# A change to a kernel

A Trainium2 kernel in Tile. Each change is traced through the code before it is run; then its result is given, and at the end why.

## The inputs

The reference program's inputs, by name, type and shape:

~~~text
x: float32 [2, 56, 56, 256]
L0_conv_wq: float32 [256, 256]
L0_conv_bq: float32 [256]
L0_conv_wk: float32 [256, 256]
L0_conv_bk: float32 [256]
L0_conv_wv: float32 [256, 256]
L0_conv_bv: float32 [256]
L0_conv_rpb: float32 [8, 13, 13]
L1_attn_wq_w: float32 [256, 256]
L1_attn_wq_b: float32 [256]
L1_attn_wk_w: float32 [256, 256]
L1_attn_wk_b: float32 [256]
L1_attn_wv_w: float32 [256, 256]
L1_attn_wv_b: float32 [256]
L1_attn_wo_w: float32 [256, 256]
L1_attn_wo_b: float32 [256]
L1_attn_wg_w: float32 [1, 1024]
L1_attn_wg_b: float32 [1]
L1_attn_kv_norm_scale: float32 [1, 8, 1, 32, 32]
L1_attn_qk_norm_scale: float32 [1, 8, 1]
L1_ffn_gate_w: float32 [256, 8]
L1_ffn_gate_b: float32 [8]
L1_ffn_W1: float32 [8, 256, 512]
L1_ffn_b1: float32 [8, 512]
L1_ffn_W2: float32 [8, 512, 256]
L1_ffn_b2: float32 [8, 256]
~~~

## The kernel

This version passes the check below. Parts that the changes do not touch are left out, as marked.

~~~python
import math
from contextlib import ExitStack
from itertools import chain
import numpy as np
import concourse.bacc as bacc
import concourse.bass as bass
import concourse.tile as tile
from concourse import mybir
from concourse._compat import with_exitstack
from concourse.bass_utils import run_bass_kernel_spmd
from concourse.masks import make_identity
F32 = mybir.dt.float32
I32 = mybir.dt.int32
# ... lines 14 to 16 left out
AX = mybir.AxisListType
PSUM = bass.MemoryType.PSUM
DRAM = bass.MemoryType.DRAM
P = 128
NB = 2
IMG = 56
L = IMG * IMG
C = 256
NG = 2
HD = 32
NH = 8
WIN = 7
QT = 8
QN = QT * QT
FT = QT + WIN - 1
KR = FT // 2
KN = KR * FT
NT = IMG // QT
VC = NH * (HD + 1)
SAFE = 60.0
TT = 112
BLK = 448
BT = BLK // NB
NST = L // BT
NTI = BLK // TT
CH = 8
NCH = TT // CH
NE, FF = 8, 512
NF = FF // P
GN_EPS = 1e-5
# ... lines 47 to 49 left out
MASKED = 1e30
LOWEST = -3e38
SL = 256
RG = NB * L + SL
NX = (2 * NB * L - NE) // SL + NE
TOK, CWC = C, C + 1
ROW = C + 16
def sure(s):
    return max(0, -((NE * (SL - 1) - 2 * BLK * (s + 1)) // SL))
def most(s):
    return 2 * BLK * (s + 1) // SL
def window_start(i):
    half = WIN // 2
    return max(i - half, 0) + (IMG - i - half - 1 if i + half >= IMG else 0)
def frame(i):
    return min(max(i * QT - WIN // 2, 0), IMG - FT)
def edge(i, n):
    return 0 if i == 0 else 2 if i == n - 1 else 1
def constants():
    c = {}
    c["gavg"] = np.kron(np.eye(P // 8), np.full((8, 8), 1 / 8)).astype(np.float32)
    ind = np.zeros((P, NG, NB, 16), np.float32)
    for g in range(NG):
        for b in range(NB):
            for p in range(P):
                ind[p, g, b, b * NH + g * 4 + p // HD] = 1
# ... lines 76 to 86 left out
    c["cand"] = np.ascontiguousarray(np.broadcast_to(cand.astype(np.float32), (P, cand.size)))
    empty = np.zeros((P, ROW), np.float32)
    empty[:, TOK] = (NB * L + np.arange(P)).astype(np.int32).view(np.float32)
    c["empty"] = empty
    tok = np.zeros((TT, NST, NTI), np.int32)
    for s in range(NST):
        for i in range(NTI):
            b, j = divmod(i, NTI // NB)
            tok[:, s, i] = b * L + s * BT + j * TT + t
    c["tok"] = tok.reshape(TT, -1)
    c["fill"] = (np.arange(2)[None, :] * P + np.arange(P)[:, None]).astype(np.float32)
    return c
def spread_rpb(rpb):
    keys = np.full((3, 3, KN, NH // 2, 2, 2, QN), -MASKED, np.float32)
    queries = np.full((3, 3, QN, NH, FT * FT), -MASKED, np.float32)
    starts = (0, 1, NT - 1)
    q = np.arange(QT)
    for er, i in enumerate(starts):
        for ec, j in enumerate(starts):
            at = np.full((NH, FT, FT, QT, QT), -MASKED, np.float32)
            for a in q:
                qr = i * QT + a
                r0 = window_start(qr)
                for b in q:
                    qc = j * QT + b
                    c0 = window_start(qc)
                    at[
                        :, r0 - frame(i) : r0 - frame(i) + WIN, c0 - frame(j) : c0 - frame(j) + WIN, a, b
                    ] = rpb[:, r0 - qr + WIN - 1 : r0 - qr + 2 * WIN - 1, c0 - qc + WIN - 1 : c0 - qc + 2 * WIN - 1]
            at = at.reshape(NH, FT * FT, QN)
            queries[er, ec] = at.transpose(2, 0, 1)
            keys[er, ec] = at.reshape(NH // 2, 2, 2, KN, QN).transpose(3, 0, 2, 1, 4)
    return keys.reshape(9, KN, -1), queries.reshape(9, QN, -1)
@with_exitstack
def hybrid_kernel(ctx: ExitStack, tc: tile.TileContext, t: dict, out: bass.AP):
# ... lines 122 to 128 stand in the diff
    ident = const.tile([P, P], F32, name="ident")
    make_identity(nc, ident)
    def load(pool, name, shape, src, eng=None, dt=F32):
        dst = pool.tile(shape, dt, name=name)
        (eng or nc.sync).dma_start(out=dst, in_=src)
# ... lines 134 to 300 stand in the diff
        const, "bo1", [TT, C], t["L1_attn_wo_b"].unsqueeze(0).to_broadcast([TT, C])
    )
    ind = load(const, "ind", [P, NG, NB, 16], t["ind"].rearrange("p (g b m) -> p g b m", g=NG, b=NB))
    rep = load(const, "rep", [16, NG, NB, P], t["rep"].rearrange("m (g b p) -> m g b p", g=NG, b=NB))
    cmask = load(const, "cmask", [TT, NCH], t["cmask"])
    lower = load(const, "lower", [TT, NE, NE], t["lower"].rearrange("p (a b) -> p a b", a=NE))
    s_sb = load(
        const,
        "s_sb",
        [P, NG, HD],
        t["L1_attn_kv_norm_scale"].rearrange("o (g h) n d e -> (o h n d) g e", g=NG),
    )
    wg_sb = const.tile([P, HD], F32, name="wg_sb")
    for h in range(4):
        nc.sync.dma_start(
            out=wg_sb[h * HD : (h + 1) * HD, :],
            in_=t["L1_attn_wg_w"].rearrange("o (d e) -> (o d) e", d=HD),
        )
    qks = const.tile([NB * NH, 1], F32, name="qks")
    for b in range(NB):
        nc.sync.dma_start(
            out=qks[b * NH : (b + 1) * NH, :],
            in_=t["L1_attn_qk_norm_scale"].rearrange("o h n -> (o h) n"),
        )
    wgb = load(const, "wgb", [NB * NH, 1], t["L1_attn_wg_b"].unsqueeze(0).to_broadcast([NB * NH, 1]))
    gw = load(const, "gw", [P, NG, NE], t["L1_ffn_gate_w"].rearrange("(k p) e -> p k e", p=P))
    gb = load(const, "gb", [TT, NE], t["L1_ffn_gate_b"].unsqueeze(0).to_broadcast([TT, NE]))
    b2 = load(const, "b2", [NE, C], t["L1_ffn_b2"])
    before = load(const, "before", [TT, TT], t["before"])
    cand = load(const, "cand", [P, 8 * NE + NX + NE], t["cand"])
    c_row, c_exp, c_num, c_num1 = (
        cand[:, i * 2 * NE : (i + 1) * 2 * NE].rearrange("p (e i) -> p e i", e=NE) for i in range(4)
    )
    c_pos, c_e = cand[:, 8 * NE : 8 * NE + NX], cand[:, 8 * NE + NX :]
    empty = load(const, "empty", [P, ROW], t["empty"])
    tok = load(const, "tok", [TT, NST * NTI], t["tok"], dt=I32)
    fill = load(const, "fill", [P, 2], t["fill"])
    every = const.tile([TT, P], F32, name="every")
    nc.gpsimd.memset(every, 1.0)
    one8 = const.tile([P, NE], F32, name="one8")
    nc.gpsimd.memset(one8, 1.0)
    l_row = const.tile([P, NX], F32, name="l_row")
    nc.vector.memset(l_row, float(NE * RG))
    l_exp = const.tile([P, NX], F32, name="l_exp")
    nc.vector.memset(l_exp, 0.0)
    for u in range(SL // P):
        nc.gpsimd.dma_start(out=xs_d[NE * RG + u * P : NE * RG + (u + 1) * P, :], in_=empty)
    sbd = const.tile([P, NG, 4, HD], F32, name="sbd")
    wbd = const.tile([P, NG, 4, HD], F32, name="wbd")
    nc.gpsimd.memset(sbd, 0.0)
    nc.gpsimd.memset(wbd, 0.0)
    for h in range(4):
        rows = slice(h * HD, (h + 1) * HD)
        nc.gpsimd.tensor_copy(sbd[rows, :, h, :], s_sb[rows])
        nc.gpsimd.tensor_tensor(
            wbd[rows, :, h, :],
            s_sb[rows],
            wg_sb[rows].unsqueeze(1).to_broadcast([HD, NG, HD]),
            ALU.mult,
# ... lines 360 to 398 stand in the diff
        xo = pool.tile([P, C], F32, tag="xo", name="xo")
        nc.vector.tensor_tensor(
            xo.rearrange("p (h d) -> p h d", h=NH),
            po[:, :, :HD],
            den.unsqueeze(2).to_broadcast([P, NH, HD]),
            ALU.mult,
# ... lines 405 to 493 stand in the diff
                    g, h = divmod(hh, 4)
                    hp = slice(h * HD, (h + 1) * HD)
                    bias = p2.tile([QN, FT * FT], F32, tag="bias", name="bias")
                    nc.sync.dma_start(
                        out=bias, in_=t["rpb_q"][kind, :, hh * FT * FT : (hh + 1) * FT * FT]
                    )
                    for b in range(NB):
                        ps = ps_s.tile([QN, FT * FT], F32, tag="ps", name="ps")
                        for k in range(2):
                            nc.tensor.matmul(
                                ps[:, k * KN : (k + 1) * KN],
                                lhsT=qb[hp, g, h % 2, b, :],
                                rhs=keys(i, j, k, b, hp, g),
                                start=True,
                                stop=True,
                            )
                        sc = p2.tile([QN, FT * FT], F32, tag="sc", name="sc")
                        nc.vector.tensor_tensor(sc, ps, bias, ALU.add)
                        high = p2.tile([QN, 1], F32, tag="high", name="high")
                        nc.vector.tensor_reduce(high, sc, AX.X, ALU.max, negate=True)
                        nc.scalar.activation(sc, sc, AF.Exp, bias=high)
                        for k in range(2):
                            pt = ps_t.tile([P, QN], F32, tag="pt", name="pt")
                            nc.tensor.transpose(
                                pt[:KN], sc[:, k * KN : (k + 1) * KN], ident[:QN, :QN]
                            )
                            pT = p2.tile([P, QN], F32, tag=f"pT{k}", name="pT")
                            nc.vector.tensor_copy(pT[:KN], pt[:KN])
                            nc.tensor.matmul(
                                po[b * QN : (b + 1) * QN, hh, :],
                                lhsT=pT[:KN],
                                rhs=vw[:KN, b, k, hh * (HD + 1) : (hh + 1) * (HD + 1)],
                                start=k == 0,
                                stop=k == 1,
                            )
                finish(p2, i, j, po, xq)
    l0.close()
    with (
        tc.tile_pool(name="l1", bufs=1) as p1,
        tc.tile_pool(name="l2", bufs=2) as p2,
        tc.tile_pool(name="l_mm", bufs=2, space=PSUM) as ps_m,
        tc.tile_pool(name="l_pu", bufs=2, space=PSUM) as ps_u,
        tc.tile_pool(name="l_acc", bufs=1, space=PSUM) as ps_a,
        tc.tile_pool(name="l_h", bufs=2, space=PSUM) as ps_h,
    ):
        NHB = NB * NH
# ... lines 540 to 552 left out
        for n in range(NG):
            qh = p1.tile([P, 4, BLK], F32, name=f"qh{n}")
            nc.gpsimd.memset(qh, 0.0)
            qhs.append(qh)
        def norm_T(x, tag, pool, xn=None):
            st = p2.tile([TT, NTI, 6], F32, tag="lst", name="lst")
            mv = p2.tile([TT, NTI, 2], F32, tag="lmv", name="lmv")
            for i in range(NTI):
                nc.vector.bn_stats(st[:, i, :], x[:, i, :])
                nc.vector.bn_aggr(mv[:, i, :], st[:, i, :])
            rs = p2.tile([TT, NTI], F32, tag="lrs", name="lrs")
            nc.vector.tensor_scalar_add(rs, mv[:, :, 1], LN_EPS)
            nc.scalar.activation(rs, rs, AF.Sqrt)
            nc.vector.reciprocal(rs, rs)
            xT = pool.tile([P, NG, BLK], F32, tag=tag, name=tag)
            if xn is None:
                xn = p1.tile([TT, NTI, C], F32, tag="xn", name="xn")
            yield
            for i in range(NTI):
                nc.vector.tensor_scalar(
                    xn[:, i, :C],
                    x[:, i, :],
                    mv[:, i, 0:1],
                    rs[:, i : i + 1],
                    ALU.subtract,
                    ALU.mult,
                )
            for g in range(NG):
                pt = ps_m.tile([P, NTI, TT], F32, tag="mm", name="pt_x")
                for i in range(NTI):
                    nc.tensor.transpose(
                        pt[:, i, :], xn[:, i, g * P : (g + 1) * P], ident[:TT, :TT]
                    )
                nc.scalar.copy(xT[:, g, :], pt.rearrange("p i t -> p (i t)"))
                yield
            return xT
        def before_pairs(s):
            nonlocal m_prev, s_prev, g_prev
            x = p2.tile([TT, NTI, C], F32, tag="x", name="x_acc")
# ... lines 592 to 598 left out
            yield
            xT = yield from norm_T(x, "xT_a", p1)
            nc.gpsimd.tensor_tensor(
                x, x, bo1.unsqueeze(1).to_broadcast([TT, NTI, C]), ALU.add
            )
            q, k, v = (
                p2.tile([P, NG, BLK], F32, tag=n, name=n) for n in ("q", "k", "v")
            )
            pd = p1.tile([P, 4, NG, BLK], F32, tag="pd", name="pd")
            for w, bias, o in ((wk1, bk1, k), (wv1, bv1, v), (wq1, bq1, q)):
                for g in range(NG):
                    ps = ps_m.tile([P, BLK], F32, tag="mm", name="p_qkv")
                    for kk in range(NG):
                        nc.tensor.matmul(
                            ps,
                            lhsT=w[:, kk, g * P : (g + 1) * P],
                            rhs=xT[:, kk, :],
# ... lines 616 to 618 left out
                    bg = bias[:, g : g + 1]
                    nc.scalar.activation(o[:, g, :], ps, AF.Identity, bias=bg)
                    if o is q:
                        nc.vector.scalar_tensor_tensor(
                            pd[:, 0, g, :], ps, bg, k[:, g, :], ALU.add, ALU.mult
                        )
                    else:
                        nc.scalar.activation(
                            pd[:, 1 if o is k else 2, g, :], ps, AF.Square, bias=bg
                        )
                    yield
            for g in range(NG):
                ps = ps_m.tile([P, BLK], F32, tag="mm", name="p_u")
                nc.tensor.matmul(
                    ps,
# ... lines 634 to 638 left out
                nc.vector.tensor_tensor(pd[:, 3, g, :], ps, k[:, g, :], ALU.mult)
                yield
            ps = ps_m.tile([P, BT], F32, tag="mm", name="p_sum")
            at = 0
            for g in range(NG):
                for b in range(NB):
                    for n in range(4):
                        nc.tensor.matmul(
                            ps[n * HD : n * HD + NHB, :],
                            lhsT=ind[:, g, b, :],
                            rhs=pd[:, n, g, b * BT : (b + 1) * BT],
                            start=at == 0,
                            stop=at == NB * NG - 1,
                        )
                    at += 1
            row = [NHB, BT]
            def part(n):
                return ps[n * HD : n * HD + NHB, :]
            sim = p1.tile(row, F32, tag="sim", name="sim")
            nc.vector.tensor_scalar_mul(sim, part(0), qks)
            rk = p1.tile(row, F32, tag="rk", name="rk")
            rv = p1.tile(row, F32, tag="rv", name="rv")
            nc.scalar.activation(rk, part(1), AF.Sqrt)
            nc.scalar.activation(rv, part(2), AF.Sqrt)
            nc.vector.tensor_scalar_max(rk, rk, NORM_MIN)
            nc.vector.scalar_tensor_tensor(rk, rv, NORM_MIN, rk, ALU.max, ALU.mult)
            nc.vector.reciprocal(rk, rk)
            gl = p2.tile(row, F32, tag="gl", name="gl")
            nc.vector.tensor_tensor(gl, part(3), rk, ALU.mult)
            yield
# ... lines 669 to 673 left out
            em = p1.tile([NHB, 2, BT], F32, tag="em", name="em")
            nc.vector.tensor_sub(em[:, 0, :], m[:, :BT], m[:, 1:])
            nc.vector.tensor_sub(em[:, 1, :], sim, m[:, 1:])
            nc.scalar.activation(em, em, AF.Exp)
            yield
            nc.vector.tensor_scalar(gl, gl, wgb, 0.0, ALU.add, ALU.max)
# ... lines 680 to 682 left out
            nc.vector.tensor_tensor_scan(
                gs, ones, gl, g_prev[:, BT - 1 : BT], ALU.mult, ALU.add
            )
            g_prev = gs
            yield
            ss = p2.tile(row, F32, tag="s", name="ss")
            nc.vector.tensor_tensor_scan(
                ss, em[:, 0, :], em[:, 1, :], s_prev[:, BT - 1 : BT], ALU.mult, ALU.add
            )
            m_prev, s_prev = m, ss
            yield
            w = p1.tile(row, F32, tag="w", name="w")
            nc.vector.tensor_scalar_add(w, ss, EPS)
            nc.vector.reciprocal(w, w)
            nc.vector.tensor_mul(w, w, em[:, 1, :])
            cf = p2.tile(row, F32, tag="cf", name="cf")
            nc.scalar.activation(cf, w, AF.Exp, scale=-1.0)
            yield
            gd = p1.tile(row, F32, tag="gd", name="gd")
            nc.vector.tensor_scalar_add(gd, gs, EPS)
            nc.vector.reciprocal(gd, gd)
            nc.vector.tensor_mul(gl, gl, rk)
            yield
            nc.vector.tensor_scalar_add(cf, cf, 1.0)
            nc.vector.reciprocal(cf, cf)
            nc.vector.tensor_mul(cf, cf, w)
            nc.vector.scalar_tensor_tensor(cf, cf, 1.0, gd, ALU.add, ALU.mult)
            yield
            ready[s] = x, q, k, v, gl, cf
        def attention(s):
            x, q, k, v, gl, cf = ready.pop(s)
            def spread(row, g):
                ps = ps_m.tile([P, BLK], F32, tag="mm", name="p_rep")
                for b in range(NB):
                    nc.tensor.matmul(
                        ps[:, b * BT : (b + 1) * BT],
# ... lines 719 to 723 left out
                return ps
            for g in range(NG):
                vg, kg, qg, qh = v[:, g, :], k[:, g, :], q[:, g, :], qhs[g]
                for h in range(4):
                    hp = slice(h * HD, (h + 1) * HD)
                    nc.scalar.copy(qh[hp, h, :], qg[hp])
                nc.vector.tensor_tensor(vg, spread(gl, g), vg, ALU.mult)
                pt = ps_m.tile([TT, NTI, P], F32, tag="mm", name="p_vt")
                for i in range(NTI):
                    nc.tensor.transpose(pt[:, i, :], vg[:, i * TT : (i + 1) * TT], ident)
                vt = p1.tile([TT, NTI, P], F32, tag="vt", name="vt")
                nc.scalar.copy(vt, pt)
                yield
                pt = ps_m.tile([TT, NTI, P], F32, tag="mm", name="p_kt")
                for i in range(NTI):
                    nc.tensor.transpose(pt[:, i, :], kg[:, i * TT : (i + 1) * TT], ident)
                km = p1.tile([TT, NTI, 4, NCH, HD], F32, tag="km", name="km")
                for c in range(NCH):
# ... lines 742 to 747 left out
                    if c % 3 == 2:
                        yield
                own = p1.tile([P, BLK], F32, tag="own", name="own")
                def pairs(n, m0, m):
                    half = n // 2
                    qc, vc, kc, oc = (
                        a.rearrange("p (c t) -> p c t", t=n) for a in (qg, vg, kg, own)
                    )
                    nc_ = BLK // n
                    shape = [P, nc_, half, half]
                    qv = p2.tile([P, BLK // n * half * half], F32, tag=f"qv{n}", name="qv")
                    qv4 = qv.rearrange("p (c t s) -> p c t s", t=half, s=half)
                    nc.gpsimd.tensor_tensor(
                        qv4,
                        qc[:, :, half:].unsqueeze(3).to_broadcast(shape),
                        vc[:, :, :half].unsqueeze(2).to_broadcast(shape),
                        ALU.mult,
                    )
                    step = max(1, nc_ * half * half // BLK)
                    cs = nc_ // step
                    for j in range(step):
                        w = cs * half * half
                        pu = ps_u.tile([P, BLK], F32, tag="pu", name="pu")
# ... lines 771 to 777 left out
                        nc.vector.tensor_tensor(
                            qv4[:, j * cs : (j + 1) * cs],
                            pu[:, :w].rearrange("p (c t s) -> p c t s", t=half, s=half),
                            kc[:, j * cs : (j + 1) * cs, :half]
                            .unsqueeze(2)
                            .to_broadcast([P, cs, half, half]),
                            ALU.mult,
                        )
                        yield
                    if half == 1:
                        add = qv.rearrange("p (c t) -> p c t", t=1)
                    else:
                        add = p1.tile([P, nc_, half], F32, tag="add", name="add")
                        nc.vector.tensor_reduce(add, qv4, AX.X, ALU.add)
                    nc.vector.tensor_add(oc[:, :, half:], oc[:, :, half:], add)
                    yield
                qv = p1.tile([P, BLK], F32, tag="qv1", name="qv")
                nc.gpsimd.tensor_tensor(qv, qg, vg, ALU.mult)
                pu = ps_u.tile([P, BLK], F32, tag="pu", name="pu")
# ... lines 797 to 803 left out
                nc.vector.tensor_tensor(own, pu, kg, ALU.mult)
                yield
                for n in (2, 4, 8):
                    yield from pairs(n, n // 2, n // 2)
                far = ps_a.tile([P, BLK], F32, tag="far", name="far")
                near = ps_a.tile([P, 4, TT], F32, tag="near", name="near")
                for i in range(NTI):
                    b = i // (NTI // NB)
                    pz = ps_m.tile([P, NCH, HD], F32, tag="mm", name="p_z")
                    for h in range(4):
                        hp = slice(h * HD, (h + 1) * HD)
# ... lines 815 to 855 left out
                    for h in range(4):
                        hp = slice(h * HD, (h + 1) * HD)
                        cols = slice(i * TT + CH, (i + 1) * TT)
# ... lines 859 to 868 left out
            for i in range(NTI):
                ps = ps_m.tile([TT, C], F32, tag="mm", name="p_out")
# ... lines 871 to 881 left out
        def route(s, x):
            nonlocal n_prev, c_prev, at_prev
            xs = p2.tile([TT, NTI, ROW], F32, tag="xs", name="xs")
            nc.gpsimd.memset(xs[:, :, CWC + NE :], 0.0)
            xT = yield from norm_T(x, "xT_f", p1, xs)
# ... lines 887 to 953 left out
            slot = p2.tile([TT, NTI, NE], F32, tag="slot", name="slot")
# ... lines 955 to 961 left out
            rows = p2.tile([TT, 2, NTI], F32, tag="rows", name="rows")
# ... lines 963 to 989 left out
            for i in range(NTI):
                ps = ps_m.tile([TT, C], F32, tag="mm", name="p_b2")
# ... lines 992 to 1001 left out
        def listed(s):
# ... lines 1003 to 1021 left out
            if hi > lo:
                at = p2.tile([P, NE], F32, tag="at", name="at")
# ... lines 1024 to 1028 left out
                some = p1.tile(small, F32, tag="some", name="some")
# ... lines 1030 to 1047 left out
                wide = [P, hi - lo, 2 * NE]
# ... lines 1049 to 1056 left out
                add = p1.tile([P, hi - lo], F32, tag="add", name="add")
# ... lines 1058 to 1097 left out
        def expert(j, xg, wj):
# ... lines 1099 to 1108 left out
            xT = p2.tile([P, NG, SL], F32, tag="xT_g", name="xT_g")
# ... lines 1110 to 1171 left out
        def together(main, *others):
            going = [[gen, n, 0] for gen, n in others]
# ... lines 1174 to 1184 left out
        for s in range(NST):
# ... lines 1186 to 1189 left out
            if tiles:
                turns = len(tiles) * (1 + NF + SL // P)
# ... lines 1192 to 1198 left out
        tiles = range(sure(NST - 2), sure(NST - 1))
        for _ in experts(tiles, numbers(tiles[0], tiles[-1] + 1)):
# ... lines 1201 to 1221 left out
        tiles = range(sure(NST - 1), NX)
        for _ in experts(tiles, numbers(tiles[0], NX)):
# ... lines 1224 to 1274 left out
~~~

## The check

Each version is built for the chip and then run in the instruction-level simulator with its race detector on. The run must end, and the outputs must be finite and agree with the reference within bounds. A version can fail by a data race, a semaphore race, a deadlock, NaN or inf, wrong values, a read of memory that it has not written, or a refusal by the build. The simulator fills memory that was never written with NaN and refuses most reads of bytes that still belong to an earlier tile. Tile gives a tile its slot at its first write; tiles of one tag take their slots in the order in which the code first writes them, while other ready work may be reordered; a deadlock over slots is found when the kernel is built.

## Change 1, to the kernel above

~~~diff
--- before.py
+++ after.py
@@ -122,7 +122,7 @@
     nc = tc.nc
     const = ctx.enter_context(tc.tile_pool(name="const", bufs=1))
     dram = ctx.enter_context(tc.tile_pool(name="dram", bufs=1, space=DRAM))
-    q_d = dram.tile([NB, C, L], F32, name="q_d")
+    q_d = [dram.tile([NB, C, BLK], F32, name=f"q_d{i}") for i in range(NT)]
     v_d = dram.tile([NB, IMG, IMG, VC], F32, name="v_d")
     x1_d = dram.tile([NB, IMG, IMG, C], F32, name="x1_d")
     xs_d = dram.tile([NE * RG + SL, ROW], F32, name="xs_d")
@@ -134,167 +134,6 @@
         return dst
     def load_wT(pool, name):
         return load(pool, name, [P, NG, C], t[name].rearrange("(k p) o -> p k o", p=P))
-    l0 = ExitStack()
-    kp = l0.enter_context(tc.tile_pool(name="l0_k", bufs=1))
-    kc = kp.tile([P, NG, NB, NT, IMG * FT], F32, name="kc")
-    top = kp.tile([P, 3, NG, NB * (L // BLK)], F32, name="top")
-    nc.vector.memset(top, 0.0)
-    with (
-        tc.tile_pool(name="gn", bufs=1) as gp,
-        tc.tile_pool(name="gn_ev", bufs=3) as ev,
-        tc.tile_pool(name="gn_ps", bufs=4, space=PSUM) as pp,
-        tc.tile_pool(name="gn_ps1", bufs=1, space=PSUM) as pp1,
-    ):
-        xT = gp.tile([P, NB, NG, L], F32, name="xT")
-        for b in range(NB):
-            for g in range(NG):
-                (nc.sync if g == 0 else nc.scalar).dma_start(
-                    out=xT[:, b, g, :], in_=t["xT"][b, g * P : (g + 1) * P, :]
-                )
-        gavg = load(gp, "gavg", [P, P], t["gavg"])
-        wq, wk, wv = (load_wT(gp, f"L0_w{n}T") for n in "qkv")
-        bq = load(gp, "bq", [P, NG], t["L0_bqP"])
-        bk = load(gp, "bk", [P, NG], t["L0_bkP"])
-        bv = load(gp, "bv", [TT, C], t["L0_conv_bv"].unsqueeze(0).to_broadcast([TT, C]))
-        values = []
-        for n in range(3):
-            o = gp.tile([TT, BLK // TT, NH, HD + 1], F32, name=f"values{n}")
-            nc.gpsimd.memset(o, 1.0)
-            values.append(o)
-        nst = L // BLK
-        st = gp.tile([P, NB * NG, nst, 6], F32, name="st")
-        mv = gp.tile([P, NB * NG, 2], F32, name="mv")
-        for b in range(NB):
-            for g in range(NG):
-                for i in range(nst):
-                    nc.vector.bn_stats(
-                        st[:, b * NG + g, i, :], xT[:, b, g, i * BLK : (i + 1) * BLK]
-                    )
-                nc.vector.bn_aggr(
-                    mv[:, b * NG + g, :],
-                    st[:, b * NG + g].rearrange("p i s -> p (i s)"),
-                )
-        nbg = NB * NG
-        chm = gp.tile([P, nbg], F32, name="chm")
-        nc.vector.tensor_copy(chm, mv[:, :, 0])
-        pm = pp1.tile([P, nbg], F32, name="pm")
-        nc.tensor.matmul(pm, lhsT=gavg, rhs=chm, start=True, stop=True)
-        gm = gp.tile([P, nbg], F32, name="gm")
-        nc.vector.tensor_copy(gm, pm)
-        dm = gp.tile([P, nbg], F32, name="dm")
-        nc.vector.tensor_sub(dm, chm, gm)
-        nc.vector.tensor_mul(dm, dm, dm)
-        nc.vector.tensor_add(dm, dm, mv[:, :, 1])
-        pv = pp1.tile([P, nbg], F32, name="pv")
-        nc.tensor.matmul(pv, lhsT=gavg, rhs=dm, start=True, stop=True)
-        gr = gp.tile([P, nbg], F32, name="gr")
-        nc.vector.tensor_scalar_add(gr, pv, GN_EPS)
-        nc.scalar.activation(gr, gr, AF.Sqrt)
-        nc.vector.reciprocal(gr, gr)
-        for b in range(NB):
-            for i in range(nst):
-                cols = slice(i * BLK, (i + 1) * BLK)
-                for g in range(NG):
-                    j = b * NG + g
-                    nc.vector.tensor_scalar(
-                        xT[:, b, g, cols],
-                        xT[:, b, g, cols],
-                        gm[:, j : j + 1],
-                        gr[:, j : j + 1],
-                        ALU.subtract,
-                        ALU.mult,
-                    )
-                for w, bias, what in ((wq, bq, "q"), (wk, bk, "k")):
-                    for g in range(NG):
-                        ps = pp.tile([P, BLK], F32, tag="pj", name=f"p{what}")
-                        for k in range(NG):
-                            nc.tensor.matmul(
-                                ps,
-                                lhsT=w[:, k, g * P : (g + 1) * P],
-                                rhs=xT[:, b, k, cols],
-                                start=k == 0,
-                                stop=k == NG - 1,
-                            )
-                        at = b * nst + i
-                        if what == "q":
-                            o = ev.tile([P, BLK], F32, tag="evq", name="evq")
-                            nc.vector.tensor_scalar(
-                                o.rearrange("p (q r c) -> p r q c", q=NT, r=QT),
-                                ps.rearrange("p (r q c) -> p r q c", q=NT, r=QT),
-                                bias[:, g : g + 1],
-                                1.0 / math.sqrt(HD),
-                                ALU.add,
-                                ALU.mult,
-                            )
-                            nc.sync.dma_start(
-                                out=q_d[b, g * P : (g + 1) * P, cols], in_=o
-                            )
-                            nc.vector.tensor_reduce(
-                                top[:, 0, g, at : at + 1], o, AX.X, ALU.max, apply_absolute_value=True
-                            )
-                            continue
-                        kv = kc[:, g, b, :, i * QT * FT : (i + 1) * QT * FT].rearrange(
-                            "p q (r c) -> p q r c", c=FT
-                        )
-                        pk = ps.rearrange("p (r c) -> p r c", c=IMG)
-                        for j in range(NT):
-                            f = frame(j)
-                            nc.scalar.activation(
-                                kv[:, j], pk[:, :, f : f + FT], AF.Identity, bias=bias[:, g : g + 1]
-                            )
-                        nc.vector.tensor_reduce(
-                            top[:, 1, g, at : at + 1], ps, AX.X, ALU.max, apply_absolute_value=True
-                        )
-                o = values[(b * nst + i) % len(values)]
-                for j in range(BLK // TT):
-                    ps = pp.tile([TT, C], F32, tag="pj", name="pvv")
-                    tok = slice(i * BLK + j * TT, i * BLK + (j + 1) * TT)
-                    for k in range(NG):
-                        nc.tensor.matmul(
-                            ps,
-                            lhsT=xT[:, b, k, tok],
-                            rhs=wv[:, k, :],
-                            start=k == 0,
-                            stop=k == NG - 1,
-                        )
-                    nc.vector.tensor_tensor(
-                        o[:, j, :, :HD],
-                        ps.rearrange("p (h d) -> p h d", h=NH),
-                        bv.rearrange("p (h d) -> p h d", h=NH),
-                        ALU.add,
-                    )
-                nc.sync.dma_start(
-                    out=v_d[b]
-                    .rearrange("r c e -> (r c) e")[cols]
-                    .rearrange("(j p) e -> p j e", p=TT),
-                    in_=o.rearrange("p j h d -> p j (h d)"),
-                )
-        nc.vector.tensor_reduce(
-            top[:NH, 2, 0, 0:1],
-            load(gp, "rp", [NH, (2 * WIN - 1) ** 2], t["L0_conv_rpb"].rearrange("h r c -> h (r c)")),
-            AX.X,
-            ALU.max,
-            apply_absolute_value=True,
-        )
-        tops = gp.tile([P, 3, NG], F32, name="tops")
-        nc.vector.tensor_reduce(tops, top, AX.X, ALU.max)
-        bka = gp.tile([P, NG], F32, name="bka")
-        nc.vector.tensor_reduce(bka, bk.unsqueeze(2), AX.X, ALU.max, apply_absolute_value=True)
-        nc.vector.tensor_add(tops[:, 1, :], tops[:, 1, :], bka)
-        nc.vector.tensor_mul(tops[:, 0, :], tops[:, 0, :], tops[:, 1, :])
-        pf = pp1.tile([1, 3, P], F32, name="pf")
-        for n, of in enumerate((tops[:, 0, 0:1], tops[:, 0, 1:2], tops[:, 2, 0:1])):
-            nc.tensor.matmul(pf[:, n, :], lhsT=of, rhs=ident, start=True, stop=True)
-        qk = gp.tile([1, NH], F32, name="qk")
-        nc.vector.tensor_reduce(
-            qk, pf[:, :NG, :].rearrange("o g (h d) -> o (g h) d", d=HD), AX.X, ALU.add
-        )
-        mx = gp.tile([1, 2], F32, name="mx")
-        nc.vector.tensor_reduce(mx[:, 0:1], qk, AX.X, ALU.max)
-        nc.vector.tensor_reduce(mx[:, 1:2], pf[:, NG, :], AX.X, ALU.max)
-        nc.vector.tensor_add(mx[:, 0:1], mx[:, 0:1], mx[:, 1:2])
-        safe = kp.tile([1, 1], I32, name="safe")
-        nc.vector.tensor_single_scalar(safe, mx[:, 0:1], SAFE, ALU.is_lt)
     wq1, wk1, wv1, wo1 = (load_wT(const, f"L1_w{n}T") for n in "qkvo")
     bq1, bk1, bv1 = (load(const, f"b{n}1", [P, NG], t[f"L1_b{n}P"]) for n in "qkv")
     bo1 = load(
@@ -360,39 +199,41 @@
         )
     ones = const.tile([NB * NH, BT], F32, name="ones")
     nc.gpsimd.memset(ones, 1.0)
-    qp = l0.enter_context(tc.tile_pool(name="l0_q", bufs=1))
+    l0 = ExitStack()
+    kp = l0.enter_context(tc.tile_pool(name="l0", bufs=1))
+    kc = kp.tile([P, NG, NB, NT, IMG * FT], F32, name="kc")
     qbs = []
     for n in range(2):
-        qb = qp.tile([P, NG, 2, NB, BLK], F32, name=f"qb{n}")
+        qb = kp.tile([P, NG, 2, NB, BLK], F32, name=f"qb{n}")
         nc.gpsimd.memset(qb, 0.0)
         qbs.append(qb)
-    def tile_rows(pool):
-        for i in range(NT):
-            qb = qbs[i % 2]
-            for g in range(NG):
-                for h in range(4):
-                    hp = slice(h * HD, (h + 1) * HD)
-                    nc.sync.dma_start(
-                        out=qb[hp, g, h % 2],
-                        in_=q_d[:, g * P + h * HD : g * P + (h + 1) * HD, i * BLK : (i + 1) * BLK].rearrange(
-                            "b p l -> p b l"
-                        ),
-                    )
-            for j in range(NT):
-                vw = pool.tile([P, NB, 2, VC], F32, tag="vw", name="vw")
-                xq = pool.tile([P, C], F32, tag="xq", name="xq")
-                for b in range(NB):
-                    for k in range(2):
-                        r = frame(i) + k * KR
-                        nc.sync.dma_start(
-                            out=vw[:KN, b, k, :],
-                            in_=v_d[b, r : r + KR, frame(j) : frame(j) + FT, :],
-                        )
-                    nc.sync.dma_start(
-                        out=xq[b * QN : (b + 1) * QN, :],
-                        in_=t["x"][b, i * QT : (i + 1) * QT, j * QT : (j + 1) * QT, :],
-                    )
-                yield i, j, qb[:, :, :, :, j * QN : (j + 1) * QN], vw, xq
+    top = kp.tile([P, 3, NG, NB * NT], F32, name="top")
+    nc.vector.memset(top, 0.0)
+    safe = kp.tile([1, 1], I32, name="safe")
+    def tile_loads(pool, i, j):
+        vw = pool.tile([P, NB, 2, VC], F32, tag="vw", name="vw")
+        xq = pool.tile([P, C], F32, tag="xq", name="xq")
+        for b in range(NB):
+            for k in range(2):
+                r = frame(i) + k * KR
+                nc.sync.dma_start(
+                    out=vw[:KN, b, k, :],
+                    in_=v_d[b, r : r + KR, frame(j) : frame(j) + FT, :],
+                )
+            nc.sync.dma_start(
+                out=xq[b * QN : (b + 1) * QN, :],
+                in_=t["x"][b, i * QT : (i + 1) * QT, j * QT : (j + 1) * QT, :],
+            )
+        return vw, xq
+    def q_loads(i):
+        qb = qbs[i % 2]
+        for g in range(NG):
+            for h in range(4):
+                hp = slice(h * HD, (h + 1) * HD)
+                nc.sync.dma_start(
+                    out=qb[hp, g, h % 2],
+                    in_=q_d[i][:, g * P + h * HD : g * P + (h + 1) * HD, :].rearrange("b p l -> p b l"),
+                )
     def finish(pool, i, j, po, xq):
         den = pool.tile([P, NH], F32, tag="den", name="den")
         nc.vector.reciprocal(den, po[:, :, HD])
@@ -405,89 +246,259 @@
         )
         nc.gpsimd.tensor_tensor(xo, xo, xq, ALU.add)
         for b in range(NB):
-            nc.sync.dma_start(
+            nc.gpsimd.dma_start(
                 out=x1_d[b, i * QT : (i + 1) * QT, j * QT : (j + 1) * QT, :],
                 in_=xo[b * QN : (b + 1) * QN, :],
             )
     def keys(i, j, k, b, rows, g):
         at = (frame(i) + k * KR) * FT
         return kc[rows, g, b, j, at : at + KN]
+    with (
+        tc.tile_pool(name="na1", bufs=1) as p1,
+        tc.tile_pool(name="na2", bufs=2) as p2,
+        tc.tile_pool(name="na3", bufs=3) as p3,
+        tc.tile_pool(name="na_pj", bufs=2, space=PSUM) as ps_p,
+        tc.tile_pool(name="na_sc", bufs=2, space=PSUM) as ps_s,
+        tc.tile_pool(name="na_po", bufs=2, space=PSUM) as ps_o,
+    ):
+        nbg = NB * NG
+        st = p1.tile([P, nbg, NT, 6], F32, name="st")
+        mv = p1.tile([P, nbg, 2], F32, name="mv")
+        def strip(i):
+            xs = p2.tile([P, NB, NG, BLK], F32, tag="xs", name="xs")
+            for b in range(NB):
+                for g in range(NG):
+                    (nc.sync if g == 0 else nc.scalar).dma_start(
+                        out=xs[:, b, g, :],
+                        in_=t["xT"][b, g * P : (g + 1) * P, i * BLK : (i + 1) * BLK],
+                    )
+            return xs
+        kept = {}
+        for i in (*range(2, NT), 0, 1):
+            kept[i] = strip(i)
+            for b in range(NB):
+                for g in range(NG):
+                    nc.vector.bn_stats(st[:, b * NG + g, i, :], kept[i][:, b, g, :])
+        gavg = load(p1, "gavg", [P, P], t["gavg"])
+        wq, wk, wv = (load_wT(p1, f"L0_w{n}T") for n in "qkv")
+        bq = load(p1, "bq", [P, NG], t["L0_bqP"])
+        bk = load(p1, "bk", [P, NG], t["L0_bkP"])
+        bv = load(p1, "bv", [TT, C], t["L0_conv_bv"].unsqueeze(0).to_broadcast([TT, C]))
+        values = []
+        for n in range(2):
+            o = p1.tile([TT, 2, NH, HD + 1], F32, name=f"values{n}")
+            nc.gpsimd.memset(o, 1.0)
+            values.append(o)
+        for j in range(nbg):
+            nc.vector.bn_aggr(mv[:, j, :], st[:, j].rearrange("p i s -> p (i s)"))
+        chm = p1.tile([P, nbg], F32, name="chm")
+        nc.vector.tensor_copy(chm, mv[:, :, 0])
+        pm = ps_p.tile([P, nbg], F32, tag="pj", name="pm")
+        nc.tensor.matmul(pm, lhsT=gavg, rhs=chm, start=True, stop=True)
+        gm = p1.tile([P, nbg], F32, name="gm")
+        nc.vector.tensor_copy(gm, pm)
+        dm = p1.tile([P, nbg], F32, name="dm")
+        nc.vector.tensor_sub(dm, chm, gm)
+        nc.vector.tensor_mul(dm, dm, dm)
+        nc.vector.tensor_add(dm, dm, mv[:, :, 1])
+        pv = ps_p.tile([P, nbg], F32, tag="pj", name="pv")
+        nc.tensor.matmul(pv, lhsT=gavg, rhs=dm, start=True, stop=True)
+        gr = p1.tile([P, nbg], F32, name="gr")
+        nc.vector.tensor_scalar_add(gr, pv, GN_EPS)
+        nc.scalar.activation(gr, gr, AF.Sqrt)
+        nc.vector.reciprocal(gr, gr)
+        def project(i):
+            xs = kept.pop(i) if i in kept else strip(i)
+            for b in range(NB):
+                for g in range(NG):
+                    j = b * NG + g
+                    nc.vector.tensor_scalar(
+                        xs[:, b, g, :],
+                        xs[:, b, g, :],
+                        gm[:, j : j + 1],
+                        gr[:, j : j + 1],
+                        ALU.subtract,
+                        ALU.mult,
+                    )
+                yield
+            for b in range(NB):
+                for w, bias, what in ((wk, bk, "k"), (wq, bq, "q")):
+                    for g in range(NG):
+                        ps = ps_p.tile([P, BLK], F32, tag="pj", name=f"p{what}")
+                        for k in range(NG):
+                            nc.tensor.matmul(
+                                ps,
+                                lhsT=w[:, k, g * P : (g + 1) * P],
+                                rhs=xs[:, b, k, :],
+                                start=k == 0,
+                                stop=k == NG - 1,
+                            )
+                        at = b * NT + i
+                        if what == "q":
+                            o = p2.tile([P, BLK], F32, tag="evq", name="evq")
+                            nc.vector.tensor_scalar(
+                                o.rearrange("p (q r c) -> p r q c", q=NT, r=QT),
+                                ps.rearrange("p (r q c) -> p r q c", q=NT, r=QT),
+                                bias[:, g : g + 1],
+                                1.0 / math.sqrt(HD),
+                                ALU.add,
+                                ALU.mult,
+                            )
+                            nc.gpsimd.dma_start(out=q_d[i][b, g * P : (g + 1) * P, :], in_=o)
+                            nc.vector.tensor_reduce(
+                                top[:, 0, g, at : at + 1], o, AX.X, ALU.max, apply_absolute_value=True
+                            )
+                            yield
+                            continue
+                        kv = kc[:, g, b, :, i * QT * FT : (i + 1) * QT * FT].rearrange(
+                            "p q (r c) -> p q r c", c=FT
+                        )
+                        pk = ps.rearrange("p (r c) -> p r c", c=IMG)
+                        for j in range(NT):
+                            f = frame(j)
+                            nc.scalar.activation(
+                                kv[:, j], pk[:, :, f : f + FT], AF.Identity, bias=bias[:, g : g + 1]
+                            )
+                        nc.vector.tensor_reduce(
+                            top[:, 1, g, at : at + 1], ps, AX.X, ALU.max, apply_absolute_value=True
+                        )
+                        yield
+                for j in range(NTI):
+                    o = values[j // 2]
+                    ps = ps_p.tile([TT, C], F32, tag="pj", name="pvv")
+                    for k in range(NG):
+                        nc.tensor.matmul(
+                            ps,
+                            lhsT=xs[:, b, k, j * TT : (j + 1) * TT],
+                            rhs=wv[:, k, :],
+                            start=k == 0,
+                            stop=k == NG - 1,
+                        )
+                    nc.vector.tensor_tensor(
+                        o[:, j % 2, :, :HD],
+                        ps.rearrange("p (h d) -> p h d", h=NH),
+                        bv.rearrange("p (h d) -> p h d", h=NH),
+                        ALU.add,
+                    )
+                    if j % 2:
+                        tok = slice(i * BLK + (j - 1) * TT, i * BLK + (j + 1) * TT)
+                        nc.gpsimd.dma_start(
+                            out=v_d[b]
+                            .rearrange("r c e -> (r c) e")[tok]
+                            .rearrange("(j p) e -> p j e", p=TT),
+                            in_=o.rearrange("p j h d -> p j (h d)"),
+                        )
+                        yield
+        tables = {}
+        def scores(i, j, g, qb):
+            kind = edge(i, NT), edge(j, NT)
+            if kind not in tables:
+                bias = p1.tile([P, NG, 2, 2 * 2 * QN], F32, tag=f"bias{kind[1]}", name="bias")
+                nc.sync.dma_start(
+                    out=bias[:KN],
+                    in_=t["rpb_k"][kind[0] * 3 + kind[1]].rearrange("k (g p c) -> k g p c", g=NG, p=2),
+                )
+                tables[kind] = bias
+            sc = ps_s.tile([P, 2, NB, 2, 2, QN], F32, tag="sc", name="sc")
+            for b in range(NB):
+                for k in range(2):
+                    for p in range(2):
+                        rows = slice(p * 2 * HD, (p + 1) * 2 * HD)
+                        nc.tensor.matmul(
+                            sc[:KN, p, b, k],
+                            lhsT=keys(i, j, k, b, rows, g),
+                            rhs=qb[rows, g, :, b, j * QN : (j + 1) * QN],
+                            start=True,
+                            stop=True,
+                        )
+            wide = [KN, 2, NB, 2 * 2 * QN]
+            ex = p3.tile([P, 2, NB, 2 * 2 * QN], F32, tag="ex", name="ex")
+            nc.vector.tensor_tensor(
+                ex[:KN],
+                sc[:KN].rearrange("n p b k h q -> n p b (k h q)"),
+                tables[kind][:KN, g].unsqueeze(2).to_broadcast(wide),
+                ALU.add,
+            )
+            nc.scalar.activation(ex[:KN], ex[:KN], AF.Exp)
+            return ex.rearrange("n p b (k h q) -> n p b k h q", k=2, h=2)
+        def context(ex, g, vw, po):
+            for p in range(2):
+                for h in range(2):
+                    hh = g * 4 + p * 2 + h
+                    for k in range(2):
+                        for b in range(NB):
+                            nc.tensor.matmul(
+                                po[b * QN : (b + 1) * QN, hh, :],
+                                lhsT=ex[:KN, p, b, k, h, :],
+                                rhs=vw[:KN, b, k, hh * (HD + 1) : (hh + 1) * (HD + 1)],
+                                start=k == 0,
+                                stop=k == 1,
+                            )
+        under_way = []
+        def advance(left):
+            while len(under_way) > left:
+                i, j, g, ex, vw, xq, po = under_way.pop(0)
+                context(ex, g, vw, po)
+                if g == NG - 1:
+                    finish(p2, i, j, po, xq)
+        turns = 0
+        for i in range(2):
+            turns = sum(1 for _ in project(i))
+        for i in range(NT):
+            going, done = project(i + 2) if i + 2 < NT else iter(()), 0
+            q_loads(i)
+            for j in range(NT):
+                vw, xq = tile_loads(p3, i, j)
+                po = ps_o.tile([P, NH, HD + 1], F32, tag="po", name="po")
+                for g in range(NG):
+                    ex = scores(i, j, g, qbs[i % 2])
+                    under_way.append((i, j, g, ex, vw, xq, po))
+                    advance(2)
+                    while done * NT * NG < (j * NG + g + 1) * turns and next(going, 0) is None:
+                        done += 1
+            for _ in going:
+                pass
+        advance(0)
+        nc.vector.tensor_reduce(
+            top[:NH, 2, 0, 0:1],
+            load(p1, "rp", [NH, (2 * WIN - 1) ** 2], t["L0_conv_rpb"].rearrange("h r c -> h (r c)")),
+            AX.X,
+            ALU.max,
+            apply_absolute_value=True,
+        )
+        tops = p1.tile([P, 3, NG], F32, name="tops")
+        nc.vector.tensor_reduce(tops, top, AX.X, ALU.max)
+        bka = p1.tile([P, NG], F32, name="bka")
+        nc.vector.tensor_reduce(bka, bk.unsqueeze(2), AX.X, ALU.max, apply_absolute_value=True)
+        nc.vector.tensor_add(tops[:, 1, :], tops[:, 1, :], bka)
+        nc.vector.tensor_mul(tops[:, 0, :], tops[:, 0, :], tops[:, 1, :])
+        pf = ps_p.tile([1, 3, P], F32, tag="pj", name="pf")
+        for n, of in enumerate((tops[:, 0, 0:1], tops[:, 0, 1:2], tops[:, 2, 0:1])):
+            nc.tensor.matmul(pf[:, n, :], lhsT=of, rhs=ident, start=True, stop=True)
+        qk = p1.tile([1, NH], F32, name="qk")
+        nc.vector.tensor_reduce(
+            qk, pf[:, :NG, :].rearrange("o g (h d) -> o (g h) d", d=HD), AX.X, ALU.add
+        )
+        mx = p1.tile([1, 2], F32, name="mx")
+        nc.vector.tensor_reduce(mx[:, 0:1], qk, AX.X, ALU.max)
+        nc.vector.tensor_reduce(mx[:, 1:2], pf[:, NG, :], AX.X, ALU.max)
+        nc.vector.tensor_add(mx[:, 0:1], mx[:, 0:1], mx[:, 1:2])
+        nc.vector.tensor_single_scalar(safe, mx[:, 0:1], SAFE, ALU.is_lt)
     flag = nc.values_load(
         safe, min_val=0, max_val=1, skip_runtime_bounds_check_because="the result of a comparison"
     )
-    with tc.If(flag > 0) as fast:
-        with (
-            tc.tile_pool(name="na", bufs=2) as p2,
-            tc.tile_pool(name="na3", bufs=3) as p3,
-            tc.tile_pool(name="na_sc", bufs=3, space=PSUM) as ps_s,
-            tc.tile_pool(name="na_po", bufs=2, space=PSUM) as ps_o,
-        ):
-            tables = {}
-            def scores(i, j, g, qb):
-                kind = edge(i, NT), edge(j, NT)
-                if kind not in tables:
-                    bias = p2.tile([P, NG, 2, 2 * 2 * QN], F32, tag=f"bias{kind[1]}", name="bias")
-                    nc.sync.dma_start(
-                        out=bias[:KN], in_=t["rpb_k"][kind[0] * 3 + kind[1]].rearrange("k (g p c) -> k g p c", g=NG, p=2)
-                    )
-                    tables[kind] = bias
-                sc = ps_s.tile([P, 2, NB, 2, 2, QN], F32, tag="sc", name="sc")
-                for b in range(NB):
-                    for k in range(2):
-                        for p in range(2):
-                            rows = slice(p * 2 * HD, (p + 1) * 2 * HD)
-                            nc.tensor.matmul(
-                                sc[:KN, p, b, k],
-                                lhsT=keys(i, j, k, b, rows, g),
-                                rhs=qb[rows, g, :, b, :],
-                                start=True,
-                                stop=True,
-                            )
-                wide = [KN, 2, NB, 2 * 2 * QN]
-                ex = p3.tile([P, 2, NB, 2 * 2 * QN], F32, tag="ex", name="ex")
-                nc.vector.tensor_tensor(
-                    ex[:KN],
-                    sc[:KN].rearrange("n p b k h q -> n p b (k h q)"),
-                    tables[kind][:KN, g].unsqueeze(2).to_broadcast(wide),
-                    ALU.add,
-                )
-                nc.scalar.activation(ex[:KN], ex[:KN], AF.Exp)
-                return ex.rearrange("n p b (k h q) -> n p b k h q", k=2, h=2)
-            def context(ex, g, vw, po):
-                for p in range(2):
-                    for h in range(2):
-                        hh = g * 4 + p * 2 + h
-                        for k in range(2):
-                            for b in range(NB):
-                                nc.tensor.matmul(
-                                    po[b * QN : (b + 1) * QN, hh, :],
-                                    lhsT=ex[:KN, p, b, k, h, :],
-                                    rhs=vw[:KN, b, k, hh * (HD + 1) : (hh + 1) * (HD + 1)],
-                                    start=k == 0,
-                                    stop=k == 1,
-                                )
-            under_way = []
-            def advance(left):
-                while len(under_way) > left:
-                    i, j, g, ex, vw, xq, po = under_way.pop(0)
-                    context(ex, g, vw, po)
-                    if g == NG - 1:
-                        finish(p2, i, j, po, xq)
-            for i, j, qb, vw, xq in tile_rows(p3):
-                po = ps_o.tile([P, NH, HD + 1], F32, tag="po", name="po")
-                for g in range(NG):
-                    ex = scores(i, j, g, qb)
-                    under_way.append((i, j, g, ex, vw, xq, po))
-                    advance(2)
-            advance(0)
-    with fast.Else():
+    with tc.If(flag == 0):
         with (
             tc.tile_pool(name="ns", bufs=2) as p2,
             tc.tile_pool(name="ns_sc", bufs=2, space=PSUM) as ps_s,
             tc.tile_pool(name="ns_pt", bufs=2, space=PSUM) as ps_t,
             tc.tile_pool(name="ns_po", bufs=2, space=PSUM) as ps_o,
         ):
-            for i, j, qb, vw, xq in tile_rows(p2):
+            for i, j in ((i, j) for i in range(NT) for j in range(NT)):
+                if j == 0:
+                    q_loads(i)
+                qb = qbs[i % 2][:, :, :, :, j * QN : (j + 1) * QN]
+                vw, xq = tile_loads(p2, i, j)
                 kind = edge(i, NT) * 3 + edge(j, NT)
                 po = ps_o.tile([P, NH, HD + 1], F32, tag="po", name="po")
                 for hh in range(NH):
~~~

### Trace

1. The diff, in order.
- `q_d` becomes seven DRAM tiles `[NB, C, BLK]`, one per query row strip.
- The whole first phase goes: resident `xT`, its statistics, the projections, the maximum test and PSUM pools `gn_ps`, `gn_ps1`.
- After the constants, `l0` now opens here with `kc`, `qb0`, `qb1`, `top`, `safe`. `tile_rows` splits into `tile_loads` and `q_loads`.
- `finish` stores `x1_d` from the gpsimd queue.
- A new block opens pools `na1` (1 buffer), `na2` (2), `na3` (3), and PSUM `na_pj`, `na_sc`, `na_po` (2 each). It holds `strip`, the statistics, `project`, `scores`, `context`, a loop that interleaves projection with attention, and then the maximum test.
- The fast branch is now unconditional, and the slow one stands under `tc.If(flag == 0)`.

2. SBUF space. The total comes near the about 208 KiB a partition usable on trn2, so it is added in bytes, with small tiles rounded up to 32.
- `const`: ident 512, four weights 8192, three biases 96, bo1 1024, ind 256, rep 2048, cmask 64, lower 256, s_sb 256, wg_sb 128, qks and wgb 64, gw 64, gb 32, b2 1024, before 448, cand (64 + 56 + 8) * 4 = 512, empty 1088, tok 224, fill 32, every 512, one8 32, l_row and l_exp 448, sbd and wbd 2048, ones 896. The sum is 20,256.
- `l0`: kc 2*2*7*56*14*4 = 87,808, two qb 28,672, top 352, safe 32. The sum is 116,864.
- `na1`: st 672, mv 32, gavg 512, weights 6144, bq and bk 64, bv 1024, values 4224, four small 128, three bias tags 12,288, rp 704, tops, bka, qk and mx 128. The sum is 25,920.
- `na2`: xs 7168*2, evq 1792*2, den 32*2, xo 1024*2. The sum is 20,032.
- `na3`: (4224 + 1024 + 4096) * 3 = 28,032.
- Total 211,104, which leaves about 1,700 bytes. It fits, as far as the printed tiles go.

3. PSUM banks. `pj` is at most 1792 bytes, one bank, times 2. `sc` is 2*2*2*2*64*4 = 4096 bytes, two banks, times 2. `po` is 1056 bytes, one bank, times 2. That is 2 + 4 + 2 = 8 banks. Inside `sc`, index `p` steps 2048 bytes, so the two 64-row halves of the array write different banks. This closes.

4. The strips. `strip(i)` makes a tile of tag `xs` in `p2`, so two slots serve the tag. The loop is `for i in (*range(2, NT), 0, 1):` with `kept[i] = strip(i)`, giving seven tiles in the order 2, 3, 4, 5, 6, 0, 1. First writes:
- strip 2 takes slot 0 and strip 3 takes slot 1;
- strip 4 needs slot 0 or slot 1 given back;
- strips 5, 6, 0 and 1 follow behind it in the same way.
Question: are strips 2 to 6 finished with after their `bn_stats`? The order, with 0 and 1 last, suggests that only those two are to survive.

5. The test is in `project`: `xs = kept.pop(i) if i in kept else strip(i)`. `kept` is filled for every i from 0 to 6, and nothing removes an entry before `project` asks for it. The first calls:
- `project(0)` pops strip 0, then `project(1)` pops strip 1;
- `going, done = project(i + 2) if i + 2 < NT else iter(()), 0` at i = 0 makes `project(2)`. Key 2 is still in `kept`, so it pops the first tile of all;
- at i = 4, `project(6)` pops strip 6.
The `else strip(i)` arm is never taken. Every strip therefore has a late accessor: the in-place `tensor_scalar` on `xs[:, b, g, :]` and the matmuls with `rhs=xs[:, b, k, :]`.

6. What the late access does to slots. A tile's release depends on all of its accessors. Strip 2 is released only after `project(2)`, and strip 3 only after `project(3)`. Strip 4's first write is its DMA, which needs one of those releases. `project(2)` starts with a `tensor_scalar` whose operands are `gm[:, j : j + 1]` and `gr[:, j : j + 1]`. `gm` comes from `pm`, `pm` from `chm`, `chm` from `mv`, and `mv` from `bn_aggr` over `st[:, j]`, which spans all seven strips. The `st` columns of strip 4 come from `bn_stats` on strip 4.
The chain closes: strip 4's DMA waits for strip 2 or 3 to be released, that waits for `project(2)` or `project(3)`, which waits for `gm`, which waits for `bn_stats` of strip 4, which waits for strip 4's DMA. No reordering of ready work opens it, since each link is a data or slot dependency. Two slots cannot hold seven live strips. It is a cycle over slots, met while the kernel is built.

7. Could it appear as a stale read instead? That would need slot 0 to pass to strip 4 while strip 2 still has accessors to come. The release waits for every accessor, so the slot is not handed over and the wait comes first.

8. Remaining places: reach of the interleaving. At i = 0, `tile_loads` reads `v_d` rows 0 to 13, covered by strips 0 and 1 (rows 0 to 15). At i = 1, `frame(1)` = 5 and rows 5 to 18 need strip 2, which `for _ in going` drains before i = 1. At i = 6, `frame(6)` = 42 and rows 42 to 55 are all written. `kc` follows the same row ranges. `q_loads(i)` reads `q_d[i]`, written by `project(i)` earlier in the code. These close.

9. Tags in attention. `under_way` keeps at most two entries after `advance(2)`, three at the moment of append, against three `ex` buffers. For `po`, tile j + 2 is first written after tile j's `finish` in code order. Bias tags hold one buffer per column kind. Kind (1, 0) first appears at i = 1 and (2, 0) at i = 6, and the older kind has no later use, so its release depends on nothing ahead. No cycle arises there.

10. The maximum test and the slow branch. `pf` is 1536 bytes in one `pj` bank, and its three matmuls write disjoint columns without accumulation, so clearing bits does no harm. `safe` is written before `values_load`. The slow branch rewrites `x1_d` through tracked DRAM tiles, and `qbs` rows outside each head half stay zero from the memset. The gpsimd stores take SBUF sources without a cast, which that queue may issue.

11. Weighing. Space and banks fit, and the attention order holds. The fault in steps 4 to 6 is certain on every schedule and precedes any execution: `kept` retains all seven strips on a two-slot tag, while the group statistics need all seven before any strip can be normalised. The forecast is a slot deadlock found by the build.

Verdict before the run: it deadlocks (chance of passing: 3 in 100).

### Result

The version deadlocked.

~~~text
DeadlockException: Deadlock detected!
Tile xs_200 (needed by I-202, InstDMACopy from kernel.py::271) is waiting for a slot of tag 'xs' (without tag= or offset=, a tile's tag is its name) of pool 'na2' (bufs=2); all of that tag's slots are held by xs_182, xs_191.
Tile xq_737 (needed by I-740, InstDMACopy from kernel.py::223) is waiting for a slot of tag 'xq' (without tag= or offset=, a tile's tag is its name) of pool 'na3' (bufs=3); all of that tag's slots are held by xq_516, xq_555, xq_651.
Tile bias_1115 (needed by I-1116, InstDMACopy from kernel.py::397) is waiting for a slot of tag 'bias0' of pool 'na1' (bufs=1); all of that tag's slots are held by bias_524.
Tile bias_1193 (needed by I-1194, InstDMACopy from kernel.py::397) is waiting for a slot of tag 'bias1' of pool 'na1' (bufs=1); all of that tag's slots are held by bias_563.
Tile bias_1645 (needed by I-1646, InstDMACopy from kernel.py::397) is waiting for a slot of tag 'bias2' of pool 'na1' (bufs=1); all of that tag's slots are held by bias_1015.
If the tiles on a line above must be live at the same time, raise bufs= for their tag or give some of them another tag.
  line 1282, in kernel: with tile.TileContext(nc) as tc:
~~~

## Trying a fix

Steps 4 to 6 found it: xs_200 is strip 4, and xs_182 and xs_191 are strips 2 and 3, held for `project`. The xq_737 and bias lines are attention waiting behind the same statistics. Only strips 0 and 1 may stay in `kept`; `project` must reload the others.

~~~diff
--- before.py
+++ after.py
@@ -276,8 +276,10 @@
         kept = {}
         for i in (*range(2, NT), 0, 1):
-            kept[i] = strip(i)
+            xs = strip(i)
+            if i < 2:
+                kept[i] = xs
             for b in range(NB):
                 for g in range(NG):
-                    nc.vector.bn_stats(st[:, b * NG + g, i, :], kept[i][:, b, g, :])
+                    nc.vector.bn_stats(st[:, b * NG + g, i, :], xs[:, b, g, :])
         gavg = load(p1, "gavg", [P, P], t["gavg"])
         wq, wk, wv = (load_wT(p1, f"L0_w{n}T") for n in "qkv")
~~~

Strips 2 to 6 now end at `bn_stats`, so two slots serve the pass and end with strips 0 and 1. `project(2)` reloads after `project(0)` gives its slot back, and so on. Attention's tags cycle in code order. No tile is added, so the 211,104 bytes counted in step 2 stay. The remaining risk is a second fault behind the deadlock, such as an uncounted space reserve or the lone `tc.If(flag == 0)`; a pass is the likelier end. Chance of passing: 85 in 100.

The patched version passed the check.

The run confirms that strips 2 to 6 give their slots back, and neither the space total nor `tc.If(flag == 0)` stopped it; it was not made on a chip. The patch cures the fault. It gives up nothing of the change: it brings the arm `else strip(i)` into use. The forecast's "No tile is added" is false: `project` makes five more `xs` tiles, and only the slot count stays the same. The code shows no other place to mend.

## Why change 1 failed

The rule is Tile's: a tile's slot comes back only when all its accessors are done, and a later tile of the tag waits for that at its first write when no slot is free. The dictionary `kept` holds no slot by itself: the slots of strips 2 and 3 are held by the accesses that `project` makes to the tiles it pops. Before the change all of `xT` lay in one tile of pool `gn`, so the statistics and the projections could both read it with no slot to hand on.

On a chip. The build stops while the instructions are being ordered, so no program exists and nothing reaches a chip.

The trace in hindsight. The forecast was right. Steps 4 to 6 decided it: two slots, `pop` taken for every strip, and `gm` depending on all seven `bn_stats`. A recount gives the same values: 20,256 + 116,864 + 25,920 + 20,032 + 28,032 = 211,104 bytes, about 1,700 below the limit, and 2 + 4 + 2 = 8 PSUM banks. The space sum in step 2 covers only printed tiles. Step 9's finding about the bias tags and the attention order stands, since the patched version keeps those lines and passes. No second fault showed.

To carry over. When a change streams data twice through a tag with few slots, list which first-pass tiles any later code still reads or writes, a dictionary lookup included. Where such tiles would hold all `bufs` slots while another tile of the tag is still to be first written, ask whether the access that would free a slot depends on a tile that still waits for one, as through a statistic over all the tiles. If it does, the build deadlocks; if it does not, the later tile only waits.
